# A change to a kernel

A Trainium2 kernel in raw Bass. Each change is traced through the code before it is run; then its result is given, and at the end why.

## The inputs

The reference program's inputs, by name, type and shape:

~~~text
x: float32 [2, 1024, 256]
cond_1024: float32 [2, 256]
L0_cond_ln1_w: float32 [256]
L0_cond_ln1_b: float32 [256]
L0_cond_ln2_w: float32 [256]
L0_cond_ln2_b: float32 [256]
L0_cond_wq: float32 [256, 256]
L0_cond_bq: float32 [256]
L0_cond_wk: float32 [256, 256]
L0_cond_bk: float32 [256]
L0_cond_wv: float32 [256, 256]
L0_cond_bv: float32 [256]
L0_cond_wo: float32 [256, 256]
L0_cond_bo: float32 [256]
L0_cond_wt_attn: float32 [256, 512]
L0_cond_bt_attn: float32 [512]
L0_cond_wt_ffn: float32 [256, 512]
L0_cond_bt_ffn: float32 [512]
L0_cond_w1: float32 [256, 1024]
L0_cond_b1: float32 [1024]
L0_cond_w2: float32 [1024, 256]
L0_cond_b2: float32 [256]
~~~

## The kernel

This version passes the check below. Parts that the changes do not touch are left out, as marked.

~~~python
from contextlib import ExitStack
import concourse.bass as bass
# ... lines 3 to 15 stand in the diff
                  wt_attn, bt_attn, wt_ffn, bt_ffn, w1, b1, w2, b2, out):
    B, S, D = x.shape
    F = w1.shape[1]
    H = 16
    HD = D // H
    DC = D // P
    FC = F // P
    NT = B * S // P
    TB = S // P
    HG = 4
    NG = B * H // HG
# ... lines 27 to 32 stand in the diff
    TG = B * S // 512
    SCALE = float(HD) ** -0.5
    assert (D, F, S, B, HD) == (256, 1024, 1024, 2, 16)
    x_tiles = x.rearrange("b (t p) d -> p (b t) d", p=P)
    out_tiles = out.rearrange("b (t p) d -> p (b t) d", p=P)
    with ExitStack() as ctx:
        def sb(name, shape, dt):
            return ctx.enter_context(nc.sbuf_tensor(name, shape, dt))
        def sem(name):
            return ctx.enter_context(nc.semaphore(name))
        x_sb = sb("x_sb", [P, NT, D], F32)
        attn_sb = sb("attn_sb", [P, NG // 2, TB, 2, HG * HD], F32)
        v_group = sb("v_group", [P, TB, HG, 32], F32)
        wq_sb = sb("wq_sb", [P, DC, D], F32)
# ... lines 47 to 59 stand in the diff
        mod_add = sb("mod_add", [P, 2, DC, B], F32)
        bn = sb("bn", [P, NT, 6], F32)
        mean_var = sb("mean_var", [P, NT, 2], F32)
        eps_col = sb("eps_col", [P, 1], F32)
# ... lines 64 to 72 stand in the diff
                return first_use.enter_context(nc.sbuf_tensor(name, shape, dt))
# ... lines 74 to 81 stand in the diff
        HID_RING = 4
        hid_full = sb("hid_full", [P, HID_RING, 512], F32)
        mlp_out_t = sb("mlp_out_t", [P, DC, 512], F32)
        sb("unused_of_work", [P, 4096 - (HID_RING + DC) * 512], F32)
        w1_high = sb("w1_high", [P, DC, F], F32R)
        w2_high = sb("w2_high", [P, FC, D], F32R)
# ... lines 88 to 93 stand in the diff
        hid_high = after_slot["hid_high"][:, :].rearrange("p (f t) -> p f t", f=FC)
        hid_low = after_slot["hid_low"][:, :].rearrange("p (f t) -> p f t", f=FC)
        xn2_low = after_slot["xn2_low"][:, :].rearrange("p (c t) -> p c t", c=DC)
        first_rows, other_rows = rest[0:NFIRST, 0, 0:P], rest[0:NCOLS - NFIRST, 1, 0:P]
# ... lines 98 to 100 left out
        xhat = attn_sb[:, :, :, :, :].rearrange("p n t o f -> p (n t o f)").rearrange("p (t d) -> p t d", d=D)
        attn_out = attn_sb[:, :, :, :, :]
        psum = ctx.enter_context(nc.psum_tensor("psum", [P, 8, 512], F32))
        ST_BANK, PV_BANK, MISC_BANK = 4, 6, 7
# ... lines 105 to 111 stand in the diff
        mod_psum, mod_step = sem("mod_psum"), sem("mod_step")
        stats_step, var_ready, std_ready, rstd_ready = (
# ... lines 114 to 129 stand in the diff
        rsum_ready, attn_ready = sem("rsum_ready"), sem("attn_ready")
        bo_added, w_high_made, w_split = sem("bo_added"), sem("w_high_made"), sem("w_split")
        c_psum = sem("c_psum")
        attn_t_ready, x1_ready = sem("attn_t_ready"), sem("x1_ready")
        stats2_step, var2_ready, std2_ready, rstd2_ready = (
            sem("stats2_step"), sem("var2_ready"), sem("std2_ready"), sem("rstd2_ready"))
        xhat2_ready, xn2_full_ready, xn2_high_ready, xn2_ready = (
            sem("xhat2_ready"), sem("xn2_full_ready"), sem("xn2_high_ready"), sem("xn2_ready"))
# ... lines 138 to 141 left out
        a_jobs = []
# ... lines 143 to 150 left out
        A_RING = 3
# ... lines 152 to 161 left out
        qk_jobs = [job for job in a_jobs if job[0] in "QK"]
# ... lines 163 to 182 left out
        def a_read(i):
            kind, b, tg, c = a_jobs[i]
            if kind == "T":
# ... lines 186 to 192 stand in the diff
        def c_before(job):
            return [x for x in c_order[:c_order.index(job)] if c_bank(*x) == c_bank(*job)][-1:]
# ... lines 195 to 208 stand in the diff
        block = ctx.enter_context(nc.Block())
        @block.sync
        def _(sp):
            def load_rows(rows, at, vec, landed):
                r = vec.rearrange("(r k) -> r k", k=P)
                sp.dma_start(rows[at:at + r.shape[0], :], r).then_inc(landed, 16)
            for at, vec in ((LN_W[0], ln1_w), (LN_B[0], ln1_b), (BT[0], bt_attn)):
                load_rows(first_rows, at, vec, first_rows_in)
            for dst, src in ((wq_sb, wq), (wk_sb, wk)):
                sp.dma_start(dst[:, :, :], src.rearrange("(c k) n -> k c n", k=P)).then_inc(wqk_in, 16)
# ... lines 219 to 222 left out
            load_x(sp, 3)
            sp.dma_start(wt_sb[:, 1, :, :], wt_ffn.rearrange("(c k) n -> k c n", k=P)).then_inc(wt_in[1], 16)
            sp.dma_start(wv_sb[:, :, :], wv.rearrange("(c k) n -> k c n", k=P)).then_inc(wv_in, 16)
            sp.wait_ge(bv_wide_made, 1)
# ... lines 227 to 264 stand in the diff
                    sp.dma_start(out_tiles[:, bass.ds(tg * 4 + 2 * pair, 2), :],
                                 x_sb[:, bass.ds(tg * 4 + 2 * pair, 2), :]).then_inc(out_stored, 16)
            sp.wait_ge(out_stored, 16 * 2 * TG)
        @block.gpsimd
        def _(pool):
            nc.gpsimd.memset(ident[:, :], 0.0).then_inc(ident_made, 1)
# ... lines 271 to 308 stand in the diff
                nc.gpsimd.tensor_tensor(
                    v_group[:, chunks, :, 0:VW],
                    v_all[:, bass.ds(group, 1), chunks, :].rearrange("p n k (j w) -> p (n k) j w", j=HG),
                    bv_groups[:, bass.ds(group, 1), :].rearrange("p n (j w) -> p n j w", j=HG).broadcast_to(
                        [P, 4, HG, VW]),
                    ALU.add).then_inc(v_group_ready, 1)
            pool.wait_ge(v_ready, 8)
            pool.wait_ge(bv_in, 16 * B)
# ... lines 317 to 323 stand in the diff
                for half in range(2):
                    pool.wait_ge(pv_step, group * STEPS - (4 - 4 * half))
# ... lines 326 to 333 stand in the diff
                nc.gpsimd.tensor_tensor(low[:, :, :], w[:, :, :], high[:, :, :], ALU.subtract).then_inc(w_split, 1)
            split_weight(0, w1_high, w1_low, w1_sb)
            refill_v(NG - 1)
            pool.wait_ge(v_group_ready, 2 * NG)
            split_weight(1, w2_high, w2_low, w2_sb)
        @block.tensor
        def _(pe):
            pe.wait_ge(ident_made, 2)
# ... lines 342 to 345 left out
            def modulation(which):
                pe.wait_ge(wt_in[which], 16)
                for f in range(4):
                    for c in range(DC):
                        last = nc.tensor.matmul(psum[:, 1 + which, f * B:(f + 1) * B],
                                                wt_sb[:, which, c, f * P:(f + 1) * P],
                                                cols[:, COND + c:COND + c + 3:2],
                                                start=(c == 0), stop=(c == DC - 1))
                last.then_inc(mod_psum, 1)
            modulation(0)
# ... lines 356 to 379 stand in the diff
                    pe.wait_ge(probs_ready, same[-1] + 1)
                elif tile > HG:
# ... lines 382 to 401 stand in the diff
                        modulation(1)
                        pe.wait_ge(mod_step, 10)
                    first_maxima(tile)
                bank = 4 + i % A_RING
                if i >= A_RING:
                    pe.wait_ge(*a_read(i - A_RING))
                if kind == "T":
                    pe.wait_ge(xhat_ready, 4 * tg + 4)
                    for t in range(4):
                        last = nc.tensor.transpose(psum[:, bank, t * P:(t + 1) * P],
# ... lines 412 to 415 left out
                if kind in "QK":
                    pe.wait_ge(wqk_in, 32)
                    w = wq_sb if kind == "Q" else wk_sb
                    for k in range(DC):
                        last = nc.tensor.matmul(psum[:, bank, :], w[:, k, c * P:(c + 1) * P],
                                                xn_t[:, k, tg * 512:(tg + 1) * 512],
                                                start=(k == 0), stop=(k == DC - 1))
                else:
                    pe.wait_ge(wv_in, 16)
                    for t in range(2):
                        token = (4 * tg + 2 * c + t) * P
                        for k in range(DC):
                            last = nc.tensor.matmul(psum[:, bank, t * D:(t + 1) * D],
                                                    xn_t[:, k, token:token + P], wv_sb[:, k, :],
                                                    start=(k == 0), stop=(k == DC - 1))
                last.then_inc(a_psum, 1)
# ... lines 432 to 440 stand in the diff
                        first_maxima(tile)
            def c_job(kind, tg, c):
# ... lines 443 to 445 left out
                if kind == "A":
                    for t in range(4):
                        b, tb = divmod(4 * tg + t, TB)
                        last = nc.tensor.transpose(
                            psum[:, bank, t * P:(t + 1) * P],
                            attn_out[:, b * DC + c, tb, :, :].rearrange("p o f -> p (o f)"), ident[:, :])
                elif kind == "O":
                    pe.wait_ge(*c_read("A", tg, DC - 1))
                    for t in range(2):
                        at = (2 * c + t) * P
                        for k in range(DC):
                            last = nc.tensor.matmul(psum[:, bank, t * D:(t + 1) * D],
# ... lines 458 to 478 left out
            def mlp_output(tg, jobs_between=()):
                for f in range(FC):
# ... lines 481 to 484 left out
                    for c in range(DC):
                        feats = slice(c * P, (c + 1) * P)
                        last = three_products(psum[:, 4 + c, :], (w2_high[:, f, feats], w2_low[:, f, feats]),
# ... lines 488 to 490 left out
            def mlp_back(tg):
                pe.wait_ge(mlp_out_t_ready, (tg + 1) * DC)
                for pair in range(2):
                    pe.wait_ge(out_ready, tg * 2 + (pair + 1))
                    for t in range(2):
                        for c in range(DC):
                            at = (2 * pair + t) * P
                            last = nc.tensor.transpose(psum[:, 6 + pair, t * D + c * P:t * D + (c + 1) * P],
                                                       mlp_out_t[:, c, at:at + P], ident[:, :])
# ... lines 500 to 523 stand in the diff
                    next_scores(1)
                    pe.wait_ge(probs_ready, (group * STEPS + step + 1) * HG)
# ... lines 526 to 529 left out
                    for j in range(HG):
                        last = nc.tensor.matmul(psum[32 * j:32 * j + 32, PV_BANK, :],
                                                v_group[:, step % TB, j, :], probs[:, step % 2, j, :],
                                                start=(step % TB == 0), stop=(step % TB == TB - 1))
                    last.then_inc(pv_step, 1)
                    next_scores(2)
# ... lines 536 to 549 stand in the diff
                            pe.wait_ge(probs_ready, NG * STEPS * HG)
                            hidden_chunk(0, 2)
                        pe.wait_ge(out_t_ready, group * 2 + half + 1)
                        for t in range(4):
                            last = nc.tensor.transpose(psum[:, MISC_BANK, t * P:(t + 1) * P],
                                                       out_t[:, t * P:(t + 1) * P], ident[:, :])
                        last.then_inc(misc_psum, 1)
                    if more:
                        continue
# ... lines 559 to 565 stand in the diff
                        c_job(*job)
                    if step in HIDDEN_STEPS:
# ... lines 568 to 594 left out
        def _(act):
# ... lines 596 to 604 left out
            def xn_out(tg, c, b):
                i = a_index[("T", b, tg, c)]
                act.wait_ge(a_psum, i + 1)
                nc.scalar.activation(xn_t[:, c, tg * 512:(tg + 1) * 512], psum[:, 4 + i % A_RING, :], ACT.Identity,
                                     bias=mod_add[:, 0, c, b:b + 1],
                                     scale=mod_mul[:, 0, c, b:b + 1]).then_inc(xn_ready, 1)
            def high_part(i):
                kind, b, tg, c = qk_jobs[i]
                at = a_index[qk_jobs[i]]
                act.wait_ge(a_psum, at + 1)
# ... lines 615 to 631 stand in the diff
                if b == 0:
                    act.wait_ge(v_ones_made, 1)
                for t in range(2):
                    kc = (4 * tg + 2 * pair + t) % TB
                    dst = v_all[:, b * HG:(b + 1) * HG, kc, :].rearrange("p g (j w) -> p g j w", j=HG)
                    nc.scalar.copy(
# ... lines 638 to 651 stand in the diff
            for i, (kind, b, tg, c) in enumerate(a_jobs):
                for tile in early_tiles(i):
                    first_turned(tile)
                if kind == "T":
                    xn_out(tg, c, b)
# ... lines 657 to 670 stand in the diff
                first_turned(tile)
            def exponentials(tile):
                act.wait_ge(st_psum, tile + 1)
                nc.scalar.activation(probs[:, tile // HG % 2, tile % HG, :], psum[:, st_bank(tile), :], ACT.Exp,
# ... lines 675 to 679 left out
            act.wait_ge(a_psum, len(a_jobs))
            for j in range(HG):
                exponentials(j)
            for group in range(NG):
                more = group + 1 < NG
                for step in range(STEPS):
                    for j in range(HG):
                        if step + 1 < STEPS or more:
# ... lines 688 to 695 stand in the diff
                            half = step // TB
                            act.wait_ge(pv_step, group * STEPS + step + 1)
                            if group or half:
                                act.wait_ge(attn_ready, group * 2 + half)
                            nc.scalar.copy(out_t, psum[:, PV_BANK, :]).then_inc(out_t_ready, 1)
            def c_job(kind, tg, c):
                act.wait_ge(c_psum, c_index[kind, tg, c] + 1)
                src = psum[:, c_bank(kind, tg, c), :]
                if kind == "A":
                    nc.scalar.copy(attn_t[:, tg % 2, c, :], src).then_inc(attn_t_ready, 1)
                else:
                    act.wait_ge(xn2_ready, DC * tg + c - 1)
                    b = tg * B // TG
                    nc.scalar.activation(rest[:, c, :], src, ACT.Identity,
                                         bias=mod_add[:, 1, c, b:b + 1],
# ... lines 711 to 738 left out
        def _(dve):
# ... lines 740 to 758 left out
            def modulation(l):
# ... lines 760 to 775 left out
                nc.vector.tensor_tensor(mod_add[:, l, :, :], mod_add[:, l, :, :], t_mod_v[:, l, 0, :, :],
                                        ALU.add).then_inc(mod_step, 1)
            def columns(first, last, bank, n):
                dve.wait_ge(cols_psum, n)
                nc.vector.tensor_copy(cols[:, first:last], psum[:, bank, 0:last - first]).then_inc(cols_ready, 1)
            columns(0, NFIRST, 0, 1)
            stats(0)
            normalise(0)
            stats(1)
# ... lines 785 to 833 stand in the diff
                    t = 4 * tg + 2 * pair
                    dve.wait_ge(bo_added, t + 2)
                    projected = psum[:, c_bank("O", tg, pair), :].rearrange("p (t d) -> p t d", d=D)
                    nc.vector.tensor_tensor(x_sb[:, t:t + 2, :], projected, x_sb[:, t:t + 2, :], ALU.add).then_inc(x1_ready, 1)
# ... lines 838 to 841 left out
                for t in range(4 * tg, 4 * tg + 4):
                    last = nc.vector.bn_aggr(mean_var[:, t, :], bn[:, t, :])
                last.then_inc(var2_ready, 1)
            def normalise2(b):
# ... lines 846 to 848 left out
                for tg in range(2 * b, 2 * b + 2):
                    if tg >= 2:
                        dve.wait_ge(c_psum, c_index["T", tg - 2, DC - 1] + 1)
                    for t in range(4):
                        at = 4 * tg + t
# ... lines 854 to 862 left out
            def early_c_job(kind, tg, c):
# ... lines 864 to 870 left out
                src = psum[:, c_bank(kind, tg, c), :]
                if kind == "A":
                    nc.vector.tensor_copy(attn_t[:, tg % 2, c, :], src).then_inc(attn_t_ready, 1)
                else:
                    if DC * tg + c:
                        dve.wait_ge(xn2_ready, DC * tg + c)
                    nc.vector.tensor_scalar(rest[:, 1, :], src, mod_mul[:, 1, c, 0:1], mod_add[:, 1, c, 0:1],
                                            ALU.mult, ALU.add).then_inc(xn2_full_ready, 1)
# ... lines 879 to 895 stand in the diff
                        dve.wait_ge(rsum_ready, group * 2 + half + 1)
                        dst = attn_out[:, group // 2, 4 * half:4 * half + 4, group % 2, :].rearrange(
                            "p t (j d) -> p t j d", j=HG)
                        nc.vector.tensor_tensor(dst, sums[:, :, :, 0:HD],
                                                rs.unsqueeze(3).broadcast_to([P, 4, HG, HD]),
                                                ALU.mult).then_inc(attn_ready, 1)
# ... lines 902 to 904 left out
            def add_output(tg):
                for pair in range(2):
                    dve.wait_ge(out_psum, tg * 2 + (pair + 1))
                    rows_of = x_sb[:, bass.ds(tg * 4 + 2 * pair, 2), :]
# ... lines 909 to 947 left out
~~~

## The check

Each version is built for the chip and then run in the instruction-level simulator with its race detector on. The run must end, and the outputs must be finite and agree with the reference within bounds. A version can fail by a data race, a semaphore race, a deadlock, NaN or inf, wrong values, a read of memory that it has not written, or a refusal by the build. The simulator fills memory that was never written with NaN and refuses most reads of bytes that still belong to an earlier tile.

## Change 1, to the kernel above

~~~diff
--- before.py
+++ after.py
@@ -3,13 +3,12 @@
 from concourse import mybir
 F32 = mybir.dt.float32
 F32R = mybir.dt.float32r
-BF16 = mybir.dt.bfloat16
 ACT = mybir.ActivationFunctionType
 ALU = mybir.AluOpType
 AX_X = mybir.AxisListType.X
 P = 128
 EPS = 1e-5
-TERMS = [(0, 0), (0, 1), (1, 0), (0, 2), (2, 0), (1, 1)]
+TERMS = [(0, 0), (0, 1), (1, 0)]
 LN_W, LN_B, BT, COND, BQ, BK, B1, B2 = (0, 12), (2, 14), (4, 16), 8, 20, 22, 24, 32
 NFIRST, NCOLS = 12, 34
 def layer_program(nc, x, cond, ln1_w, ln1_b, ln2_w, ln2_b, wq, bq, wk, bk, wv, bv, wo, bo,
@@ -27,6 +26,8 @@
     VW = HD + 1
     NTERM = len(TERMS)
     KS = NTERM * HD
+    ROWS = 64
+    NP = B * H // 2
     SLOTS = 3
     HS = S // 512
     STEPS = HS * TB
@@ -47,13 +48,10 @@
         wk_sb = sb("wk_sb", [P, DC, D], F32)
         wv_sb = sb("wv_sb", [P, DC, D], F32)
         wo_sb = sb("wo_sb", [P, DC, D], F32)
-        w1_sb = sb("w1_sb", [P, DC, F], F32)
-        w2_sb = sb("w2_sb", [P, FC, D], F32)
         cols = sb("cols", [P, NCOLS], F32)
         bv_wide = sb("bv_wide", [P, B, H, VW], F32)
         bo_all = sb("bo_all", [P, D], F32)
         ident = sb("ident", [P, P], F32)
-        ident_bf = sb("ident_bf", [P, P], BF16)
         t_mod = sb("t_mod", [P, 8, B], F32)
         mod_one = sb("mod_one", [P, 2, DC, B], F32)
         mod_mul = sb("mod_mul", [P, 2, DC, B], F32)
@@ -64,9 +62,8 @@
         std = sb("std", [P, NT + 1], F32)
         rstd = sb("rstd", [P, NT], F32)
         rest = sb("rest", [P, 2, 512], F32)
-        row_max = sb("row_max", [P, 2, TB], F32)
-        neg_max = sb("neg_max", [P, 2, 2, TB], BF16)
-        neg_max_t = sb("neg_max_t", [16, HG, P], BF16)
+        neg_max = sb("neg_max", [P, 2, 2 * TB], F32R)
+        neg_max_t = sb("neg_max_t", [2 * TB, 2, P], F32R)
         rsum = sb("rsum", [P, 4 * HG], F32)
         with ExitStack() as first_use:
             def sb1(name, shape, dt):
@@ -74,8 +71,8 @@
             wt_sb = sb1("wt_sb", [P, 2, DC, 2 * D], F32)
             v_all = sb1("v_all", [P, NG, TB, HG * VW], F32)
             work = sb1("work", [P, 4096], F32)
-            parts = sb1("parts", [P, 2 * 3, B * DC * S], BF16)
-            stack = sb1("stack", [P, SLOTS * HG * 2, S], BF16)
+            parts = sb1("parts", [P, 4, B * DC * S], F32R)
+            stack = sb1("stack", [P, SLOTS * HG, S], F32R)
         w1_low = sb("w1_low", [P, DC, F], F32R)
         w2_low = sb("w2_low", [P, FC, D], F32R)
         sb("unused_of_v_all", [P, 8 * D + NG * TB * HG * VW - 2 * DC * F], F32)
@@ -88,6 +85,8 @@
         attn_t = sb("attn_t", [P, 2, DC, 512], F32)
         xhat2 = sb("xhat2", [P, 2, 4, D], F32)
         xn2_high = sb("xn2_high", [P, DC, TG * 512], F32R)
+        w1_sb = sb("w1_sb", [P, DC, F], F32)
+        w2_sb = sb("w2_sb", [P, FC, D], F32)
         after_slot = {name: sb(name, [P, 8 * 512], F32R) for name in
                       sorted(("hid_high", "hid_low", "xn2_low"),
                              key=lambda n: (NG - 3 + ("xn2_low", "hid_high", "hid_low").index(n)) % SLOTS)}
@@ -105,7 +104,7 @@
         first_rows_in, other_rows_in = sem("first_rows_in"), sem("other_rows_in")
         wt_in = [sem("wt_attn_in"), sem("wt_ffn_in")]
         x_in = [sem(f"x_in{tg}") for tg in range(TG)]
-        wqk_in, wv_in, late_in = sem("wqk_in"), sem("wv_in"), sem("late_in")
+        wqk_in, wv_in, late_in, w12_in = sem("wqk_in"), sem("wv_in"), sem("late_in"), sem("w12_in")
         bv_wide_made, bv_in = sem("bv_wide_made"), sem("bv_in")
         ident_made, ones_made, v_ones_made = sem("ident_made"), sem("ones_made"), sem("v_ones_made")
         cols_psum, cols_ready = sem("cols_psum"), sem("cols_ready")
@@ -114,16 +113,13 @@
             sem("stats_step"), sem("var_ready"), sem("std_ready"), sem("rstd_ready"))
         xhat_ready, xn_ready = sem("xhat_ready"), sem("xn_ready")
         a_psum = sem("a_psum")
-        high_ready, rest_ready, mid_ready, parts_ready = (
-            sem("high_ready"), sem("rest_ready"), sem("mid_ready"), sem("parts_ready"))
-        full_ready = sem("full_ready")
+        high_ready, parts_ready = sem("high_ready"), sem("parts_ready")
         v_ready = sem("v_ready")
-        stack_in = [sem(f"stack_in{j}") for j in range(HG)]
-        smax_psum, smax_read, neg_ready = sem("smax_psum"), sem("smax_read"), sem("neg_ready")
-        neg_high = sem("neg_high")
+        stack_in = [sem(f"stack_in{p}") for p in range(2)]
+        smax_psum, smax_read = sem("smax_psum"), sem("smax_read")
         misc_psum = sem("misc_psum")
         neg_t_ready = sem("neg_t_ready")
-        max_row_in = [sem(f"max_row_in{j}") for j in range(HG)]
+        max_row_in = [sem(f"max_row_in{p}") for p in range(2)]
         st_psum, probs_ready = sem("st_psum"), sem("probs_ready")
         pv_step = sem("pv_step")
         v_group_ready, out_t_ready = sem("v_group_ready"), sem("out_t_ready")
@@ -186,7 +182,7 @@
                 return xn_ready, DC * tg + c + 1
             if kind == "V":
                 return v_ready, 2 * (2 * tg + c + 1)
-            return high_ready if b else rest_ready, qk_jobs.index(a_jobs[i]) + 1
+            return parts_ready, qk_jobs.index(a_jobs[i]) + 1
         def c_read(kind, tg, c):
             done = {"A": attn_t_ready, "O": x1_ready, "T": xn2_full_ready}[kind]
             return done, [x for x in c_order if x[0] == kind].index((kind, tg, c)) + 1
@@ -195,14 +191,21 @@
         def token_slice(b, c, tg):
             at = (b * DC + c) * S + (tg % (TG // B)) * 512
             return slice(at, at + 512)
-        def head_in_stack(slot, j, side, first, size):
-            return bass.ds(slot + ((2 * j + side) * S + first), size)
-        def slot_of(group):
-            return (group % SLOTS) * (HG * 2 * S)
-        def misc_use(group, j):
-            return j + 1 if group == 0 else HG + 6 * (group - 1) + j + 1 + (j >= 2)
+        def rows_of(j, n):
+            return slice(ROWS * (j // 2), ROWS * (j // 2) + n)
+        def head_in_stack(group, j, side, first, size):
+            at = ((group % SLOTS) * HG + 2 * (j % 2) + side) * S + first
+            return slice(at, at + size)
+        def max_tile(tile):
+            unit, half = divmod(tile, 2)
+            pair, qc = divmod(unit, TB)
+            return pair, 2 * (1 - half) + pair % 2, qc
+        def turn_use(pair):
+            group, odd = divmod(pair, 2)
+            return pair + 1 if group == 0 else 2 + 4 * (group - 1) + 1 + 2 * odd
+        def out_use(group, half):
+            return 2 + 4 * group + (2 * half + 2 if group + 1 < NG else half + 1)
         stack_flat = stack[:, :, :].rearrange("p a t -> p (a t)")
-        parts_flat = parts[:, :, :]
         def load_x(engine, tg):
             tiles = slice(4 * tg, 4 * tg + 4)
             engine.dma_start(x_sb[:, tiles, :], x_tiles[:, tiles, :]).then_inc(x_in[tg], 16)
@@ -227,38 +230,43 @@
             for b in range(B):
                 sp.dma_start(bv_wide[:, b, :, 0:HD],
                              bv.rearrange("(h d) -> h d", d=HD).partition_broadcast(P)).then_inc(bv_in, 16)
-            for dst, src in ((wo_sb, wo), (w1_sb, w1), (w2_sb, w2)):
-                sp.dma_start(dst[:, :, :], src.rearrange("(c k) n -> k c n", k=P)).then_inc(late_in, 16)
+            sp.dma_start(wo_sb[:, :, :], wo.rearrange("(c k) n -> k c n", k=P)).then_inc(late_in, 16)
             sp.dma_start(bo_all[:, :], bo.partition_broadcast(P)).then_inc(late_in, 16)
-            def load_head(group, pair, odd, j):
-                p0 = 64 * odd + 16 * j
-                slot = (group % SLOTS) * (HG * 2)
-                for t, (a, b) in enumerate(TERMS):
-                    src = parts_flat[p0:p0 + HD, a:4 + b:3 + b - a, bass.ds(pair * S, S)]
-                    at = slot + 2 * j
-                    sp.dma_start(stack[t * HD:(t + 1) * HD, bass.ds(at, 2), :], src).then_inc(stack_in[j], 16)
-            def store_max(group, j):
-                slot = slot_of(group)
-                sp.wait_ge(neg_t_ready, 4 * group + j + 1)
-                for part in range(2):
-                    sp.dma_start(stack_flat[KS + part:KS + part + 1, head_in_stack(slot, j, 0, 0, S)],
-                                 neg_max_t[part * TB:(part + 1) * TB, j, :]).then_inc(max_row_in[j], 16)
+            def load_pair(group, pair):
+                at = (group % SLOTS) * HG + 2 * pair
+                for j in (pair, pair + 2):
+                    p0 = 64 * (group % 2) + HD * j
+                    for t, (a, b) in enumerate(TERMS):
+                        row = ROWS * (j // 2) + t * HD
+                        sp.dma_start(stack[row:row + HD, at:at + 2, :].bitcast(F32),
+                                     parts[p0:p0 + HD, a:3 + b:2 + b - a, bass.ds((group // 2) * S, S)].bitcast(F32)).then_inc(stack_in[pair], 16)
+            def store_max(group, pair):
+                sp.wait_ge(neg_t_ready, 2 * group + pair + 1)
+                for j in (pair, pair + 2):
+                    row = ROWS * (j // 2) + KS
+                    sp.dma_start(stack_flat[row:row + 1, head_in_stack(group, j, 0, 0, S)].bitcast(F32),
+                                 neg_max_t[TB * (j // 2):TB * (j // 2) + TB, pair, :].bitcast(F32)).then_inc(max_row_in[pair], 16)
+            sp.wait_ge(ones_made, SLOTS)
             sp.wait_ge(parts_ready, 4)
-            for j in range(HG):
-                load_head(0, 0, 0, j)
-            for j in range(HG):
-                sp.wait_ge(stack_in[j], 16 * NTERM)
-                load_head(1, 0, 1, j)
-                store_max(0, j)
+            for pair in range(2):
+                load_pair(0, pair)
+            for pair in range(2):
+                sp.wait_ge(stack_in[pair], 32 * NTERM)
+                load_pair(1, pair)
+                store_max(0, pair)
             sp.wait_ge(parts_ready, len(qk_jobs))
             for group in range(2, NG):
                 sp.wait_ge(st_psum, (group - 2) * (STEPS * HG) + 1)
-                for j in range(HG):
-                    sp.wait_ge(stack_in[j], 16 * NTERM * group)
-                    load_head(group, group // 2, group % 2, j)
-                    store_max(group - 1, j)
-            for j in range(HG):
-                store_max(NG - 1, j)
+                for pair in range(2):
+                    sp.wait_ge(stack_in[pair], 32 * NTERM * group)
+                    load_pair(group, pair)
+                    store_max(group - 1, pair)
+            for pair in range(2):
+                sp.wait_ge(stack_in[pair], 32 * NTERM * NG)
+            for dst, src in ((w1_sb, w1), (w2_sb, w2)):
+                sp.dma_start(dst[:, :, :], src.rearrange("(c k) n -> k c n", k=P)).then_inc(w12_in, 16)
+            for pair in range(2):
+                store_max(NG - 1, pair)
             with sp.Fori(0, TG) as tg:
                 for pair in range(2):
                     sp.wait_ge(out_ready, 2 + tg * 2 + (pair + 1))
@@ -271,38 +279,14 @@
             pool.wait_ge(ident_made, 1)
             nc.gpsimd.affine_select(out=ident[:, :], in_=ident[:, :], compare_op=ALU.not_equal, fill=1.0,
                                     base=0, pattern=[[-1, P]], channel_multiplier=1).then_inc(ident_made, 1)
-            pool.wait_ge(ident_made, 2)
-            nc.gpsimd.tensor_copy(ident_bf[:, :], ident[:, :]).then_inc(ident_made, 1)
             nc.gpsimd.memset(bv_wide[:, :, :, :], 0.0).then_inc(bv_wide_made, 1)
             nc.gpsimd.memset(v_all[:, :, :, :], 1.0).then_inc(v_ones_made, 1)
             nc.gpsimd.memset(v_group[:, :, :, :], 0.0).then_inc(v_ones_made, 1)
-            pool.wait_ge(v_ones_made, 2)
             for s in range(SLOTS):
-                sides = stack[KS:P, s * HG * 2:(s + 1) * HG * 2, :]
-                nc.gpsimd.memset(sides[:, 1::2, :], 1.0).then_inc(ones_made, 1)
-            pool.wait_ge(ones_made, SLOTS)
-            def low_part(i):
-                kind, b, tg, c = qk_jobs[i]
-                side = 3 * (kind == "K")
-                pool.wait_ge(mid_ready, i + 1)
-                nc.gpsimd.tensor_tensor(parts[:, side + 2, token_slice(b, c, tg)], rest[:, i % 2, :],
-                                        parts[:, side + 1, token_slice(b, c, tg)],
-                                        ALU.subtract).then_inc(parts_ready, 1)
-            def rest_part(i):
-                kind, b, tg, c = qk_jobs[i]
-                pool.wait_ge(full_ready, i - len(qk_jobs) // B + 1)
-                pool.wait_ge(high_ready, i + 1)
-                nc.gpsimd.tensor_tensor(rest[:, i % 2, :], rest[:, i % 2, :],
-                                        parts[:, 3 * (kind == "K"), token_slice(b, c, tg)],
-                                        ALU.subtract).then_inc(rest_ready, 1)
-            first_of_1 = len(qk_jobs) // B
-            for i in range(first_of_1):
-                low_part(i)
-            for i in range(first_of_1, len(qk_jobs)):
-                rest_part(i)
-                if i > first_of_1:
-                    low_part(i - 1)
-            low_part(len(qk_jobs) - 1)
+                for base in (32, 96):
+                    sides = stack[base:base + 32, s * HG:(s + 1) * HG, :]
+                    last = nc.gpsimd.memset(sides[:, 1::2, :], 1.0)
+                last.then_inc(ones_made, 1)
             bv_groups = bv_wide[:, :, :, :].rearrange("p b h w -> p (b h w)").rearrange("p (n w) -> p n w", n=NG)
             def fill_v(group, half):
                 chunks = slice(half * 4, half * 4 + 4)
@@ -317,7 +301,7 @@
             pool.wait_ge(v_ones_made, 2)
             for half in range(2):
                 fill_v(0, half)
-            pool.wait_ge(late_in, 16 * 4)
+            pool.wait_ge(late_in, 16 * 2)
             for t in range(NT):
                 nc.gpsimd.tensor_tensor(x_sb[:, t, :], x_sb[:, t, :], bo_all[:, :], ALU.add).then_inc(bo_added, 1)
             def refill_v(group):
@@ -326,8 +310,7 @@
                     fill_v(group, half)
             with pool.Fori(1, NG - 1) as group:
                 refill_v(group)
-            for j in range(HG):
-                pool.wait_ge(stack_in[j], 16 * NTERM * NG)
+            pool.wait_ge(w12_in, 32)
             def split_weight(i, high, low, w):
                 nc.gpsimd.tensor_copy(high[:, :, :], w[:, :, :]).then_inc(w_high_made, 1)
                 pool.wait_ge(w_high_made, i + 1)
@@ -356,24 +339,24 @@
             pe.wait_ge(other_rows_in, 16 * 7)
             nc.tensor.transpose(psum[:, 3, 0:NCOLS - NFIRST], other_rows,
                                 ident[0:NCOLS - NFIRST, 0:NCOLS - NFIRST]).then_inc(cols_psum, 1)
-            def scores_for_max(tile, slot, j, qc, half):
+            def scores_for_max(tile, half):
+                pair, j, qc = max_tile(tile)
                 if half == 0 and tile >= 2:
                     pe.wait_ge(smax_read, tile - 1)
                 last = nc.tensor.matmul(
-                    psum[:, 2 * (qc % 2) + half, :],
-                    stack_flat[0:KS, head_in_stack(slot, j, 0, qc * P, P)],
-                    stack_flat[0:KS, head_in_stack(slot, j, 1, half * 512, 512)],
+                    psum[:, 2 * (tile % 2) + half, :],
+                    stack_flat[rows_of(j, KS), head_in_stack(pair // 2, j, 0, qc * P, P)],
+                    stack_flat[rows_of(j, KS), head_in_stack(pair // 2, j, 1, half * 512, 512)],
                     start=True, stop=True)
                 if half == 1:
                     last.then_inc(smax_psum, 1)
-            def turn_max(head, j):
-                if head:
-                    pe.wait_ge(neg_t_ready, head)
-                pe.wait_ge(neg_ready, head + 1)
-                nc.tensor.transpose(psum[0:16, MISC_BANK, 0:64].bitcast(BF16),
-                                    neg_max[:, j % 2, :, :].rearrange("p a t -> p (a t)"),
-                                    ident_bf[:, :]).then_inc(misc_psum, 1)
-            def scores_for_exp(slot, step, j, tile):
+            def turn_max(pair):
+                if pair:
+                    pe.wait_ge(neg_t_ready, pair)
+                pe.wait_ge(smax_read, (pair + 1) * 2 * TB)
+                nc.tensor.transpose(psum[0:2 * TB, MISC_BANK, 0:P], neg_max[:, pair % 2, :].bitcast(F32),
+                                    ident[:, :]).then_inc(misc_psum, 1)
+            def scores_for_exp(group, step, j, tile):
                 half, kc = divmod(step, TB)
                 same = [u for u in range(max(tile - HG, 0), tile) if st_bank(u) == st_bank(tile)]
                 if same:
@@ -382,20 +365,19 @@
                     pe.wait_ge(smax_read, NG * HG * TB)
                 last = nc.tensor.matmul(
                     psum[:, st_bank(tile), :],
-                    stack_flat[0:KS + 2, head_in_stack(slot, j, 1, kc * P, P)],
-                    stack_flat[0:KS + 2, head_in_stack(slot, j, 0, half * 512, 512)],
+                    stack_flat[rows_of(j, KS + 1), head_in_stack(group, j, 1, kc * P, P)],
+                    stack_flat[rows_of(j, KS + 1), head_in_stack(group, j, 0, half * 512, 512)],
                     start=True, stop=True)
                 last.then_inc(st_psum, 1)
                 return last
             def first_maxima(tile):
-                head, qc = divmod(tile, TB)
-                if qc == 0:
-                    pe.wait_ge(stack_in[head % HG], 16 * NTERM * (head // HG + 1))
+                pair, j, qc = max_tile(tile)
+                if qc == 0 and tile % 2 == 0:
+                    pe.wait_ge(stack_in[pair % 2], 32 * NTERM * (pair // 2 + 1))
                 for half in range(2):
-                    scores_for_max(tile, slot_of(head // HG), head % HG, qc, half)
-                if qc == 3 and head:
-                    turn_max(head - 1, head - 1)
-            pe.wait_ge(ident_made, 3)
+                    scores_for_max(tile, half)
+                if qc == 3 and tile % 2 == 1 and pair:
+                    turn_max(pair - 1)
             for i, (kind, b, tg, c) in enumerate(a_jobs):
                 for tile in early_tiles(i):
                     if tile == 0:
@@ -432,9 +414,8 @@
             late_tiles = range(early_tiles(len(a_jobs) - 1).stop, (HG + 1) * TB)
             for i in range(len(a_jobs) - A_RING, len(a_jobs)):
                 pe.wait_ge(*a_read(i))
-            pe.wait_ge(ones_made, SLOTS)
             for j in range(HG):
-                pe.wait_ge(max_row_in[j], 32)
+                pe.wait_ge(max_row_in[j % 2], 32)
                 scores_for_exp(0, 0, j, j)
                 if j % 2:
                     for tile in late_tiles[j // 2::2]:
@@ -500,24 +481,22 @@
                     last.then_inc(out_psum, 1)
             def group_steps(group):
                 more = group + 1 < NG
-                slot, next_slot = slot_of(group), slot_of(group + 1)
                 for step in range(STEPS):
-                    ahead = (group + 1) * HG + 1 + step // 4
-                    ahead_group, ahead_j = divmod(ahead, HG)
-                    qc = (2 * step) % TB
+                    ahead = 2 * ((group + 1) * STEPS + 4 + step)
+                    pair = ahead // (2 * TB)
                     last_of_group = step + 1 == STEPS
                     def next_scores(j):
                         if last_of_group and not more:
                             return
                         if last_of_group:
-                            pe.wait_ge(max_row_in[j], 32 * (group + 2))
-                        scores_for_exp(next_slot if last_of_group else slot, (step + 1) % STEPS, j,
+                            pe.wait_ge(max_row_in[j % 2], 32 * (group + 2))
+                        scores_for_exp(group + last_of_group, (step + 1) % STEPS, j,
                                        (group * STEPS + step + 1) * HG + j)
                     def max_scores(tile, half):
-                        if ahead < NG * HG:
-                            scores_for_max(ahead * TB + qc + tile, slot_of(ahead_group), ahead_j, qc + tile, half)
-                    if step % 4 == 0 and ahead < NG * HG:
-                        pe.wait_ge(stack_in[ahead_j], 16 * NTERM * (ahead_group + 1))
+                        if ahead < NG * HG * TB:
+                            scores_for_max(ahead + tile, half)
+                    if ahead % (2 * TB) == 0 and ahead < NG * HG * TB:
+                        pe.wait_ge(stack_in[pair % 2], 32 * NTERM * (pair // 2 + 1))
                     max_scores(0, 0)
                     next_scores(0)
                     max_scores(0, 1)
@@ -536,14 +515,14 @@
                     max_scores(1, 0)
                     next_scores(3)
                     max_scores(1, 1)
-                    if step % 4 == 0 and more:
-                        if step % TB == 0 and (group or step):
+                    if step % TB == 4 and more:
+                        if group or step > TB:
                             pe.wait_ge(attn_ready, group * 2 + step // TB)
-                        turn_max((group + 1) * HG + step // 4, step // 4)
+                        turn_max(2 * (group + 1) + step // TB)
                     if step % TB == TB - 1:
                         half = step // TB
                         if more:
-                            pe.wait_ge(neg_t_ready, (group + 1) * HG + 2 * half + 2)
+                            pe.wait_ge(neg_t_ready, 2 * (group + 1) + half + 1)
                         else:
                             pe.wait_ge(attn_ready, group * 2 + half)
                         if last_of_group and not more:
@@ -559,7 +538,7 @@
                     if step == 0:
                         pe.wait_ge(smax_read, NG * HG * TB)
                         pe.wait_ge(attn_ready, NG)
-                        pe.wait_ge(late_in, 16 * 4)
+                        pe.wait_ge(late_in, 16 * 2)
                     for job in c_early.get(step, ()):
                         if job in A_OF_GROUP_6:
                             pe.wait_ge(attn_ready, 2 * (NG - 1))
@@ -615,17 +594,8 @@
                 if i == 0:
                     act.wait_ge(cols_ready, 2)
                 col = (BQ if kind == "Q" else BK) + c
-                if b:
-                    act.wait_ge(parts_ready, i - 1)
-                    nc.scalar.activation(rest[:, i % 2, :], psum[:, 4 + at % A_RING, :],
-                                         ACT.Identity, bias=cols[:, col:col + 1]).then_inc(full_ready, 1)
-                nc.scalar.activation(parts[:, 3 * (kind == "K"), token_slice(b, c, tg)], psum[:, 4 + at % A_RING, :],
+                nc.scalar.activation(parts[:, 2 * (kind == "K"), token_slice(b, c, tg)], psum[:, 4 + at % A_RING, :],
                                      ACT.Identity, bias=cols[:, col:col + 1]).then_inc(high_ready, 1)
-            def middle_part(i):
-                kind, b, tg, c = qk_jobs[i]
-                act.wait_ge(rest_ready, i + 1)
-                nc.scalar.copy(parts[:, 3 * (kind == "K") + 1, token_slice(b, c, tg)],
-                               rest[:, i % 2, :]).then_inc(mid_ready, 1)
             def v_out(b, tg, pair):
                 at = a_index[("V", b, tg, pair)]
                 act.wait_ge(a_psum, at + 1)
@@ -638,14 +608,15 @@
                         dst[:, :, :, 0:HD],
                         psum[:, 4 + at % A_RING, t * D:(t + 1) * D].rearrange("p (g j d) -> p g j d", g=HG, j=HG)
                     ).then_inc(v_ready, 1)
-            def turned_max(group, j):
-                act.wait_ge(misc_psum, misc_use(group, j))
-                if group:
-                    act.wait_ge(max_row_in[j], 32 * group)
-                nc.scalar.copy(neg_max_t[:, j, :], psum[0:16, MISC_BANK, 0:64].bitcast(BF16)).then_inc(neg_t_ready, 1)
+            def turned_max(pair):
+                act.wait_ge(misc_psum, turn_use(pair))
+                if pair > 1:
+                    act.wait_ge(max_row_in[pair % 2], 32 * (pair // 2))
+                nc.scalar.copy(neg_max_t[:, pair % 2, :], psum[0:2 * TB, MISC_BANK, 0:P]).then_inc(neg_t_ready, 1)
             def first_turned(tile):
-                if tile % TB == 3 and tile > TB:
-                    turned_max(0, tile // TB - 1)
+                pair, j, qc = max_tile(tile)
+                if qc == 3 and tile % 2 == 1 and pair:
+                    turned_max(pair - 1)
             deviation(0)
             deviation(1)
             act.wait_ge(mod_step, 5)
@@ -657,14 +628,10 @@
                 if kind in "QK":
                     n = qk_jobs.index(a_jobs[i])
                     high_part(n)
-                    if n % (len(qk_jobs) // B):
-                        middle_part(n - 1)
                     if n in (2, 3):
                         deviation(n)
-                if kind == "V" and tg % (TG // B) == 0 and c == 0:
-                    middle_part((b + 1) * len(qk_jobs) // B - 1)
-                    if b:
-                        nc.scalar.activation(std[:, NT:NT + 1], eps_col[:, 0:1], ACT.Exp)
+                if kind == "V" and b and tg % (TG // B) == 0 and c == 0:
+                    nc.scalar.activation(std[:, NT:NT + 1], eps_col[:, 0:1], ACT.Exp)
                 if kind == "V":
                     v_out(b, tg, c)
             for tile in range(early_tiles(len(a_jobs) - 1).stop, (HG + 1) * TB):
@@ -688,8 +655,8 @@
                             if j == 0 and (group or step):
                                 act.wait_ge(pv_step, group * STEPS + step)
                             exponentials((group * STEPS + step + 1) * HG + j)
-                        if j == 1 and step % 4 == 1 and more:
-                            turned_max(group + 1, step // 4)
+                        if j == 1 and step % TB == 5 and more:
+                            turned_max(2 * (group + 1) + step // TB)
                         if j == 1 and step == DEV2_STEP and not more:
                             deviation2(0)
                         if step % TB == TB - 1 and j == 1:
@@ -785,49 +752,40 @@
             modulation(0)
             normalise(1)
             columns(NFIRST, NCOLS, 3, 2)
-            def rest_part(i):
+            def low_part(i):
                 kind, b, tg, c = qk_jobs[i]
                 at = a_index[qk_jobs[i]]
                 dve.wait_ge(high_ready, i + 1)
-                if i >= 2:
-                    dve.wait_ge(parts_ready, i - 1)
                 col = (BQ if kind == "Q" else BK) + c
+                side = 2 * (kind == "K")
                 nc.vector.scalar_tensor_tensor(
-                    out=rest[:, i % 2, :], in0=psum[:, 4 + at % A_RING, :], scalar=cols[:, col:col + 1],
-                    in1=parts[:, 3 * (kind == "K"), token_slice(b, c, tg)],
-                    op0=ALU.add, op1=ALU.subtract).then_inc(rest_ready, 1)
-            def tile_max(tile, j, qc):
+                    out=parts[:, side + 1, token_slice(b, c, tg)], in0=psum[:, 4 + at % A_RING, :],
+                    scalar=cols[:, col:col + 1],
+                    in1=parts[:, side, token_slice(b, c, tg)].bitcast(F32),
+                    op0=ALU.add, op1=ALU.subtract).then_inc(parts_ready, 1)
+            def tile_max(tile):
+                pair, j, qc = max_tile(tile)
                 dve.wait_ge(smax_psum, tile + 1)
-                at = 2 * (qc % 2)
-                nc.vector.reduce_max(row_max[:, j % 2, qc:qc + 1],
-                                     psum[:, at:at + 2, :].rearrange("p a q -> p (a q)"), AX_X).then_inc(smax_read, 1)
-            def negate(head, j):
-                dve.wait_ge(smax_read, (head + 1) * TB)
-                nc.vector.tensor_scalar(neg_max[:, j % 2, 0, :], row_max[:, j % 2, :], -1.0, None,
-                                        ALU.mult).then_inc(neg_high, 1)
-                dve.wait_ge(neg_high, head + 1)
-                nc.vector.scalar_tensor_tensor(out=neg_max[:, j % 2, 1, :], in0=row_max[:, j % 2, :], scalar=-1.0,
-                                               in1=neg_max[:, j % 2, 0, :], op0=ALU.mult,
-                                               op1=ALU.subtract).then_inc(neg_ready, 1)
-            def first_maxima(tile):
-                head, qc = divmod(tile, TB)
-                tile_max(tile, head % HG, qc)
-                if qc == TB - 1:
-                    negate(head, head % HG)
+                if pair > 1 and qc == 0 and tile % 2 == 0:
+                    dve.wait_ge(misc_psum, turn_use(pair - 2))
+                at, col = 2 * (tile % 2), TB * (j // 2) + qc
+                nc.vector.tensor_reduce(neg_max[:, pair % 2, col:col + 1],
+                                        psum[:, at:at + 2, :].rearrange("p a q -> p (a q)"), AX_X, ALU.max,
+                                        negate=True).then_inc(smax_read, 1)
             for i, (kind, b, tg, c) in enumerate(a_jobs):
                 for tile in early_tiles(i):
                     if tile == 0:
                         modulation(1)
-                    first_maxima(tile)
-                if kind in "QK" and b == 0:
+                    tile_max(tile)
+                if kind in "QK":
                     n = qk_jobs.index(a_jobs[i])
-                    rest_part(n)
+                    low_part(n)
                     if n in (0, 1):
                         stats(n + 2)
                     if n in (3, 4):
                         normalise(n - 1)
             for tile in range(early_tiles(len(a_jobs) - 1).stop, (HG + 1) * TB):
-                first_maxima(tile)
+                tile_max(tile)
             def residual(tg):
                 for pair in range(2):
                     dve.wait_ge(c_psum, c_index["O", tg, pair] + 1)
@@ -879,17 +837,13 @@
                     split_xn2(tg, c, 1)
             for group in range(NG):
                 for step in range(STEPS):
-                    ahead = (group + 1) * HG + 1 + step // 4
-                    qc = (2 * step) % TB
-                    if ahead < NG * HG:
-                        tile_max(ahead * TB + qc, ahead % HG, qc)
-                        tile_max(ahead * TB + qc + 1, ahead % HG, qc + 1)
-                        if step % 4 == 3:
-                            negate(ahead, ahead % HG)
+                    ahead = 2 * ((group + 1) * STEPS + 4 + step)
+                    if ahead < NG * HG * TB:
+                        tile_max(ahead)
+                        tile_max(ahead + 1)
                     if step % TB == TB - 1:
                         half = step // TB
-                        dve.wait_ge(misc_psum, misc_use(group + 1, 2 * half + 1) + 1 if group + 1 < NG
-                                    else misc_use(NG, half))
+                        dve.wait_ge(misc_psum, out_use(group, half))
                         sums = psum[:, MISC_BANK, :].rearrange("p (t j w) -> p t j w", t=4, j=HG)
                         rs = rsum[:, :].rearrange("p (t j) -> p t j", t=4)
                         nc.vector.reciprocal(rs, sums[:, :, :, HD]).then_inc(rsum_ready, 1)
~~~

### Trace

1. Hunks in order.
 - TERMS drops to three, so KS = 48. ROWS and NP appear.
 - w1_sb and w2_sb move into the reused region. ident_bf and row_max go. neg_max, neg_max_t, parts and stack become F32R.
 - w12_in is new. high, rest, mid, full and neg semaphores shrink to high_ready and parts_ready. stack_in and max_row_in become two each.
 - Helpers: rows_of, head_in_stack, max_tile, turn_use, out_use.
 - SP loads head pairs (j, j+2) into rows 0 and 64, then w1 and w2 late.
 - Pool memsets stack rows 32..63 and 96..127, and no longer makes low parts.
 - PE takes maxima in the new tile order and turns one pair at a time through bank 7.
 - ACT makes high parts and turned copies.
 - DVE makes low parts and negated maxima.

2. Does the memory fit? The first-use region is wt 8192 + v_all 17408 + work 16384 + parts 65536 + stack 49152 = 156672 bytes. Printed tensors outside it add up to 55024. The sum 211696 is under about 208 KiB. The same sum for the old version is 211952, so the new one is smaller. Any allocation in the omitted lines is unchanged.

3. Does the reused layout line up? w1_low and w2_low end at 16384, the filler at 25600, and the work replacement at 41984. w1_high and w2_high reach 58368, attn_t 66560, xhat2 74752, xn2_high 91136, w1_sb 99328 and w2_sb 107520. That is exactly where parts ends, so each after_slot covers one 16384-byte stack slot. The w1/w2 loads follow `sp.wait_ge(stack_in[pair], 32 * NTERM * NG)`, when every read of parts has landed. Pool writes w1_high only after `pool.wait_ge(w12_in, 32)`.

4. Are the term slices right? `a:3 + b:2 + b - a` gives 0,2; 0,3; 1,2 for the three terms: high/high, high/low, low/high. One pair adds 2·3·16 = 96 = 32·NTERM to its semaphore. The bitcasts keep these SP DMAs from being casts, which the Trainium skill's DMA page allows only from GpSimd.

5. Is row 48 written? Side 1 gets 1.0 by memset, and the loads cover rows 0..47 only. `sp.wait_ge(ones_made, SLOTS)` orders memset before loads. Only the base 96 memset increments. By the Trainium skill's GPSIMD reference an instruction completes when all eight cores have signalled, and each core takes instructions in turn, so cores 2 and 3 have finished base 32 first. Side 0 row 48 comes from store_max, and the exp matmul waits on max_row_in.

6. Low parts: DVE waits high_ready, reads PSUM and the high part, and increments parts_ready. a_read for Q/K now names parts_ready, which follows both readers of the bank. The dropped rest buffer needs no wait here.

7. Maxima banks: tile n uses banks 2(n%2) and +1, and waits smax_read ≥ n−1, which is the read of n−2. For neg_max, pair 2 at tile 32 waits misc_psum ≥ 1 and pair 4 waits turn_use(2) = 3. Both turns are issued earlier, so reuse is ordered.

8. Counts on bank 7: the start gives 1 and 2. Group 0 turns at step 4 (3), outputs at 7 (4), turns at 12 (5), outputs at 15 (6). turn_use(2) = 3, out_use(0,0) = 4, turn_use(3) = 5, out_use(0,1) = 6. The last group gives 31 and 32. At step 4 of group g, 50+32g maxima are issued and 48+32g are required. neg_t_ready and attn_ready protect the bank in both directions.

9. Slots: group 3 reloads slot 0 after st_psum ≥ 65, past group 0's 64 score tiles. Group 0 step 12 needs stack_in[0] ≥ 288. load_pair(2,0) precedes store_max(1,0), so the main loop has no cycle.

10. Does startup have a cycle? The 40 starting maxima are pair 0 in tiles 0..15, pair 1 in 16..31, and half of pair 2 in 32..39. PE issues turn_max(pair−1) where `qc == 3 and tile % 2 == 1`. For pair 0 that is tile 23, and for pair 1 it is tile 39, the very last. The old code turned its last needed head (head 3) at tile 35.

11. PE after the projections runs, for j = 0..3, `pe.wait_ge(max_row_in[j % 2], 32)`, then scores, and only for odd j `for tile in late_tiles[j // 2::2]`. At j = 1 it needs max_row_in[1] ≥ 32. That comes from store_max(0,1), behind neg_t_ready ≥ 2, behind turned_max(1), behind the transpose at tile 39. If tile 39 belongs to late_tiles, PE issues it only after this wait, so PE, ACT and SP wait on one another for ever. The old schedule allowed late tiles after 35.

12. Is late_tiles non-empty? The body of early_tiles is left out, so this is not settled by printed lines. At most two late tiles fit the old code: with three or more, the stride-2 issue order would break DVE's in-order smax_psum count. With two, tile 38 goes after j = 1 and tile 39 after j = 3, just what the `j // 2::2` spread provides. All three engines also keep loops over the late range. This makes a non-empty range likelier than an empty one, though unproved.

13. Precision: high plus low with three products drops only low·low. The rounded negative maximum is one shift per query and cancels in the softmax. neg_max_t rows 8(j//2)+qc match the columns tile_max writes.

14. Weighing: slots, layout, bank 7 counts and reuse waits close. One place stays open, the max_row_in[1] wait placed before late tile 39. With any late tile it is a certain hang on every schedule, met before the first group. With none, the version should pass. The forecast leans to deadlock, with real doubt owing to the omitted early_tiles.

Verdict before the run: it deadlocks (chance of passing: 45 in 100).

### Result

The version was refused by the build.

~~~text
AssertionError: memset: ap has dtype dt.float32r, which MEMSET cannot write (the compiler back end fails NEFF generation with NCC_IXCG864, an ISA check); memset a float32 bitcast of the access pattern instead, ap.bitcast(dt.float32), which fills it with the constant's float32 bits (a float32r matmul truncates the low 12 mantissa bits of whatever the tile holds)
  line 899, in kernel: layer_program(nc, *args)
  line 276, in layer_program: @block.gpsimd
  line 288, in _: last = nc.gpsimd.memset(sides[:, 1::2, :], 1.0)
~~~

## Trying a fix

The message says that MEMSET cannot write an access pattern of dtype float32r. It arises in the Pool block, at `last = nc.gpsimd.memset(sides[:, 1::2, :], 1.0)`. There `sides` is a slice of `stack`, and the change turned `stack` from BF16 into F32R with `stack = sb1("stack", [P, SLOTS * HG, S], F32R)`. The old memset wrote BF16, so the dtype line set the fault off; step 5 followed the rows but not the dtype. A repair has to fill the same bytes with 1.0 through a float32 view, since the matmuls still need `stack` as F32R. The low 12 mantissa bits of 1.0 are zero, so truncation keeps it. The other printed memsets write `ident`, `bv_wide`, `v_all` and `v_group`; the last two are declared F32 in print, and none of these lines is changed. No second printed memset has this slip.

~~~diff
--- before.py
+++ after.py
@@ -286,5 +286,5 @@
                 for base in (32, 96):
                     sides = stack[base:base + 32, s * HG:(s + 1) * HG, :]
-                    last = nc.gpsimd.memset(sides[:, 1::2, :], 1.0)
+                    last = nc.gpsimd.memset(sides[:, 1::2, :].bitcast(F32), 1.0)
                 last.then_inc(ones_made, 1)
             bv_groups = bv_wide[:, :, :, :].rearrange("p b h w -> p (b h w)").rearrange("p (n w) -> p n w", n=NG)
~~~

The view keeps element size, shape and addresses, so the memset now writes float32 ones, and no count or space total moves. The refusal came before the PE, ACT and DVE blocks were built, so it may hide another fault. The main risk is the wait on `max_row_in[1]` ahead of tile 39: if any late tile exists, PE, ACT and SP deadlock. The left-out body of `early_tiles` decides that, so the odds are near even. Chance of passing: 46 in 100.

The patched version failed with a data race.

~~~text
RaceCondition: Serialization hazard (Pool instruction with Q7 core 2 writing SBUF partitions 32-47 then Pool instruction with Q7 core 0 writing SBUF partitions 32-47): the earlier instruction is Pool instruction #10 and engine Pool is only synchronized with Pool instructions through #5 when the current instruction issues; two Q7 cores both reading, or both writing, the same 16 SBUF partitions at the same time can corrupt data and hang the Pool engine (seen on trn2 hardware). Make the Pool engine wait for the earlier instruction's completion before it issues the current one.
Earlier instruction:
I-295 :  PL Memset out=[dt.float32@v_group_set:[[1024, 128], [1, 1024]]] mode=Const constant=0  update:S[v_ones_made]++1
Current instruction:
I-296 :  PL Memset out=[dt.float32@stack_set+394240:[[12288, 32], [2048, 2], [1, 1024]]] mode=Const constant=1065353216 
~~~

### A second try, on top of the first

The dtype refusal is gone, and a second fault of the same memsets shows. Pool instruction #10, the `v_group` memset, has core 2 on partitions 32-47. The next memset starts at partition 32, so core 0 takes 32-47, and Pool is synchronized only through #5. The change deleted `pool.wait_ge(v_ones_made, 2)` before the loop and `pool.wait_ge(ones_made, SLOTS)` after it. Both must return, the second likely: `fill_v` later puts core 2 on 32-47 again. Only the base 96 memset increments, but both bases use cores 0 and 1, which take them in order. The patch also closes what steps 10 and 11 trace, as yet unseen in a run: `max_row_in[1]` is awaited at j = 1 although it needs tile 39, likely a late tile. Issuing all of `late_tiles` before the j loop removes that cycle, and changes nothing if the range is empty.

~~~diff
--- before.py
+++ after.py
@@ -283,4 +283,5 @@
             nc.gpsimd.memset(v_all[:, :, :, :], 1.0).then_inc(v_ones_made, 1)
             nc.gpsimd.memset(v_group[:, :, :, :], 0.0).then_inc(v_ones_made, 1)
+            pool.wait_ge(v_ones_made, 2)
             for s in range(SLOTS):
                 for base in (32, 96):
@@ -288,4 +289,5 @@
                     last = nc.gpsimd.memset(sides[:, 1::2, :].bitcast(F32), 1.0)
                 last.then_inc(ones_made, 1)
+            pool.wait_ge(ones_made, SLOTS)
             bv_groups = bv_wide[:, :, :, :].rearrange("p b h w -> p (b h w)").rearrange("p (n w) -> p n w", n=NG)
             def fill_v(group, half):
@@ -415,10 +417,9 @@
             for i in range(len(a_jobs) - A_RING, len(a_jobs)):
                 pe.wait_ge(*a_read(i))
+            for tile in late_tiles:
+                first_maxima(tile)
             for j in range(HG):
                 pe.wait_ge(max_row_in[j % 2], 32)
                 scores_for_exp(0, 0, j, j)
-                if j % 2:
-                    for tile in late_tiles[j // 2::2]:
-                        first_maxima(tile)
             def c_job(kind, tg, c):
                 bank = c_bank(kind, tg, c)
~~~

Both Pool waits name increments that earlier Pool instructions make, so they cannot deadlock, and they order each change of core mapping. Late maxima keep their ascending order and need only `smax_read`, `stack_in` and `neg_t_ready`, none of which depends on the first exponentials. No semaphore total changes. What remains is a hazard in the left-out lines, a race detector that does not take the base 96 increment for base 32, or a precision bound; together these leave moderate doubt. Chance of passing: 70 in 100.

The patched version passed the check.

The run confirms the float32 view and the Pool order, though the patched version was not run on a chip. The patch cures both faults. `pool.wait_ge(ones_made, SLOTS)` and the move of `late_tiles` were not tested alone, and the move rests on the left-out `early_tiles`. Given up: overlap between the Pool memsets, and any mixing of late maxima with the first scores. "Both must return" is proven only for the first wait.

## Why change 1 failed

The builder's rule, stated in its message, is that a memset may not write float32r; `BF16` protected the line before the change.

The second rule concerns Pool. The Trainium skill's GPSIMD reference says that consecutive Pool instructions are no barrier between the Q7 cores. The cores are counted from the operand's start partition, so a change of start partition can hand the same 16 partitions to another core. If both instructions read, or both write, those partitions, a wait on completion or an explicit drain must then stand between the two. The two removed waits had protected these lines: one before the memsets of `stack`, one after them.

On a chip. The build refuses this version, so no program exists and nothing reaches a chip.

The trace in hindsight. Step 5 went wrong. It looked at this very memset and asked who writes row 48 and in what order, but took for granted that a float32r operand is legal there. The clue was printed: the same diff adds `.bitcast(F32)` to the DMAs on `stack`, `parts` and `neg_max_t`, while the memset has none.

Step 5 also named the wrong cores. Thirty-two partitions from base 32 and from base 96 both fall on cores 0 and 1, not 2 and 3. Its conclusion that the base 96 increment covers base 32 still stands, because the same two cores take both in order. It missed the hazard against the `v_group` memset before them, where cores 2 and 3 write partitions 32 to 63. The deleted lines `pool.wait_ge(v_ones_made, 2)` and `pool.wait_ge(ones_made, SLOTS)` were the clue.

The hang of steps 10 to 12 was ranked first, though a build refusal precedes any wait. Its tile numbers recount correctly: `qc == 3 and tile % 2 == 1` with pair 2 gives tile 39. No run shows whether it was real, since the patched version issues every late tile before the wait on `max_row_in[1]`. Step 14 is wrong that one place alone stays open and that the version should pass when there is no late tile: the memset is refused whatever `early_tiles` returns.

To carry over. When a change turns a buffer's dtype into float32r, check each instruction that writes the buffer against that dtype, memsets included. When it deletes a Pool wait between instructions with different start partitions, count the Q7 cores from each start partition before calling the wait spare.
